# A change to a kernel

A Trainium2 kernel in Tile for eight cores. Each change is traced through the code before it is run; then its result is given, and at the end why.

## The inputs

From the reference program:

~~~python
kernel_name = 'mk_cond_seq_d2_seqx_r4_2e5cb8'
~~~

The reference program's inputs, by name, type and shape, before any split over the cores:

~~~text
x: bfloat16 [2, 1024, 256]
cond_2048: bfloat16 [2, 512]
mask_BxS_ff1: bfloat16 [2, 1024]
mask_BxSx1_fk1: bfloat16 [2, 1024, 1]
L0_cond_norm_w: bfloat16 [256]
L0_cond_norm_b: bfloat16 [256]
L0_cond_q_w: bfloat16 [256, 256]
L0_cond_q_b: bfloat16 [256]
L0_cond_k_w: bfloat16 [256, 256]
L0_cond_k_b: bfloat16 [256]
L0_cond_v_w: bfloat16 [256, 256]
L0_cond_v_b: bfloat16 [256]
L0_cond_emb_w: bfloat16 [512, 512]
L0_cond_emb_b: bfloat16 [512]
L0_cond_sb_norm_w: bfloat16 [256]
L0_cond_sb_norm_b: bfloat16 [256]
L0_cond_out_w: bfloat16 [256, 256]
L0_cond_out_b: bfloat16 [256]
L1_cond_ln_w: bfloat16 [256]
L1_cond_ln_b: bfloat16 [256]
L1_cond_Wq: bfloat16 [256, 256]
L1_cond_bq: bfloat16 [256]
L1_cond_Wk: bfloat16 [256, 256]
L1_cond_bk: bfloat16 [256]
L1_cond_Wv: bfloat16 [256, 256]
L1_cond_bv: bfloat16 [256]
L1_cond_W_emb: bfloat16 [512, 512]
L1_cond_b_emb: bfloat16 [512]
L1_cond_ln2_w: bfloat16 [256]
L1_cond_ln2_b: bfloat16 [256]
L1_cond_W_out: bfloat16 [256, 256]
L1_cond_b_out: bfloat16 [256]
~~~

## The kernel

This version passes the check below. Parts that the changes do not touch are left out, as marked.

~~~python
import math
from contextlib import ExitStack
import ml_dtypes
import numpy as np
from concourse import bass, mybir
from concourse.masks import make_identity
from concourse.kernels.custom_comms.operand import DstId, remote_transfer
from concourse.libnrt import PhysicalAddress, get_dma_mask_from_physical, logical_to_physical_core_id
AF = mybir.ActivationFunctionType
OP = mybir.AluOpType
AX = mybir.AxisListType
ET = mybir.EngineType
F32 = mybir.dt.float32
I32 = mybir.dt.int32
BF = mybir.dt.bfloat16
EPS = 1e-5
SHIFT = 24.0
GROUPS = [list(range(8))]
def input_shard_spec():
    return {
        "x": ("core_a", ("core_b", "hbm"), None),
        "cond_2048": ("core_a", None),
        "mask_BxS_ff1": ("core_a", None),
        "mask_BxSx1_fk1": ("core_a", None, None),
    }
def chip_of(arm):
    rank = arm.logical % 8
    phys = lambda r: logical_to_physical_core_id(arm.logical - rank + r, arm.node_id_4, trn_type="TRN2")
    assert phys(rank) == int(arm) % 128 and all(phys(r) // 8 == phys(rank) // 8 for r in range(8))
    return rank, phys(rank), phys
def run(*gens):
    res = [None] * len(gens)
    live = list(range(len(gens)))
    while live:
        for i in list(live):
            try:
                next(gens[i])
            except StopIteration as e:
                res[i] = e.value
                live.remove(i)
    return res
def stagger(first, second, extras, warm):
    order = [(0, 1), (1, 1), (0, 3), (1, 1), (3, 1), (0, 1), (1, 1), (0, 1), (1, 1), (0, 1), (2, 1), (1, 2), (0, 1), (2, 1), (1, 2)]
    gens = [first, second]
    for i, n in order:
        for _ in range(n):
            extras.pop(0)() if i == 2 else warm() if i == 3 else next(gens[i])
    return run(first, second)
def kernel(tc, ins, outs):
# ... lines 50 to 63 left out
    ):
        def bank(name, dt=F32):
            return psm.tile([128, 512] if dt == F32 else [128, 1024], dt, name=name, tag="m")
        def abank(name, dt=F32):
            return psa.tile([128, 512] if dt == F32 else [128, 1024], dt, name=name, tag="acc")
        def sbank(name, dt=F32):
            return pss.tile([128, 1024] if dt == F32 else [128, 2048], dt, name=name, tag="s")
        wq = wp.tile([128, 2, 256], BF, name="wq")
        wk = wp.tile([128, 2, 256], BF, name="wk")
        wv = wp.tile([128, 2, 256], BF, name="wv")
        ct = wp.tile([128, 8], BF, name="ct")
        pcv = lambda w: w.rearrange("(c p) n -> p c n", p=128)
        par, ind = ct[:, 0:4], ct[:, 4:8]
        identity = wp.tile([128, 128], BF, name="identity")
        make_identity(nc, identity[:])
        ident = identity[:]
        xq = wp.tile([128, 2, 256], BF, name="xq")
        nc.sync.dma_start(out=xq[:], in_=x[0].rearrange("(t p) d -> p t d", p=128))
        nc.scalar.dma_start(out=wk[:], in_=pcv(ins["L0_cond_k_w"][:, :]))
        rows1 = wp.tile([4, 128], BF, name="rows1")
        rowsq = wp.tile([2, 128], BF, name="rowsq")
# ... lines 85 to 89 left out
        rowsm = wp.tile([8, 128], BF, name="rowsm")
        nc.sync.dma_start(out=rowsm[:], in_=ins["mask_BxS_ff1"][0].rearrange("(r p) -> r p", p=128))
        kq = [wp.tile([128, 2, 2, 128], BF, name=f"kq{i}") for i in range(4)]
        vq = [wp.tile([128, 2, 16, 17], BF, name=f"vq{i}") for i in range(4)]
        kvx = ExitStack()
        cckv = kvx.enter_context(tc.collective(replica_groups=GROUPS, shared_outs=[t_[:] for t_ in kq[1:] + vq[1:]], sems=6, alternate_barrier_sems=True))
        def send_quarter(qs, sems):
            for arm in tc.SwitchCoreId([ET.Pool], n=256):
                rank, src, phys = chip_of(arm)
                taken, transfers = 0, []
                for i in range(1, 4):
                    r = (rank & 4) + ((rank - i) & 3)
                    free = get_dma_mask_from_physical(src, phys(r)) & ~taken
                    mask = sum(1 << e for e in [e for e in range(16) if free >> e & 1][:4])
                    taken |= mask
                    to = PhysicalAddress.from_phys(phys(r))
                    transfers.append(remote_transfer(dst_ids=[DstId(rid=to.rid, pnc=to.pnc)], dma_engine_mask=mask, remote_sem=sems[i - 1].sem, src=qs[0][:], dst=qs[i][:]))
                cckv.remote_dma_fused(transfers)
        pid_sp = nc.sync.partition_id()
        nc.sync.dma_start(out=wv[:], in_=pcv(ins["L0_cond_v_w"][:, :]))
        def brow(name):
            t = wp.tile([128, 256], BF, name="b_" + name)
            nc.sync.dma_start(out=t[:], in_=ins[name][:].partition_broadcast(128))
            return t
        vb = brow("L0_cond_v_b")
        rows2 = wp.tile([26, 128], BF, name="rows2")
        r = 0
        rix = {}
        for k, ap_ in [("cond", ins["cond_2048"][0])] + [(k, ins[k][:]) for k in [
                "L0_cond_emb_b", "L0_cond_sb_norm_w", "L0_cond_sb_norm_b",
                "L1_cond_ln_w", "L1_cond_ln_b", "L1_cond_bq", "L1_cond_b_emb", "L1_cond_ln2_w", "L1_cond_ln2_b"]]:
            n = ap_.shape[0] // 128
            nc.sync.dma_start(out=rows2[r:r + n, :], in_=ap_.rearrange("(c p) -> c p", p=128))
            rix[k] = r
            r += n
        m1row = wp.tile([2, 128], BF, name="m1row")
        nc.sync.dma_start(out=m1row[:], in_=ins["mask_BxSx1_fk1"][0, bass.ds((pid_sp & 3) * 256, 256), 0].rearrange("(t p) -> t p", p=128))
        def wload(name, nk):
            t = wp.tile([128, nk, ins[name].shape[1]], BF, name="w_" + name)
            nc.sync.dma_start(out=t[:], in_=pcv(ins[name][:, :]))
            return t
        wo0 = wload("L0_cond_out_w", 2)
        we0 = wload("L0_cond_emb_w", 4)
        ob0 = brow("L0_cond_out_b")
        wk1 = wload("L1_cond_Wk", 2)
        wv1 = wload("L1_cond_Wv", 2)
        we1 = wload("L1_cond_W_emb", 4)
        wq1 = wload("L1_cond_Wq", 2)
        bv1 = brow("L1_cond_bv")
        wo1 = wload("L1_cond_W_out", 2)
        bo1 = brow("L1_cond_b_out")
        zt = wp.tile([128, 512], BF, name="zt")
        nc.vector.memset(zt[:], 0.0)
        pid_v = nc.vector.partition_id()
        act0 = wp.tile([1, 1], F32, name="act0")
        nc.vector.memset(act0[:], 0.0)
        nc.scalar.activation(act0[:], act0[:], AF.Exp)
        v1 = wp.tile([128, 2, 8, 33], BF, name="v1")
        nc.gpsimd.memset(v1[:, :, :, 32:33], 1.0)
        mhalf = wp.tile([128, 2], F32, name="mhalf")
        nc.gpsimd.memset(mhalf[:], -0.5)
        ebase = wp.tile([128, 2], F32, name="ebase")
        nc.gpsimd.memset(ebase[:], math.e)
        def g_rstd(src, name, centre=None):
            s6 = ap.tile([128, 6], F32, name="s6_" + name, tag="s6", bufs=4)
            mv = ap.tile([128, 2], F32, name="mv_" + name, tag="mv", bufs=8)
            ve = ap.tile([128, 1], F32, name="ve_" + name, tag="ve", bufs=4)
            rs = ap.tile([128, 1], F32, name="rs_" + name, tag="rs", bufs=8)
            nc.vector.bn_stats(s6[:], src)
            yield
            nc.vector.bn_aggr(mv[:], s6[:])
            yield
            nc.vector.tensor_scalar(ve[:], mv[:, 1:2], EPS, None, OP.add)
            nc.gpsimd.tensor_tensor(rs[:], ve[:], mhalf[:, 0:1], OP.pow)
            if centre is not None:
                nc.vector.tensor_scalar(centre, src, mv[:, 0:1], None, OP.subtract)
            yield
            return mv[:, 0:1], rs[:]
        def g_diag(src, name):
            xc = ap.tile([128, 256], BF, name="xc_" + name, tag="xc", bufs=4)
            dg = ap.tile([128, 128], BF, name="dg_" + name, tag="dg", bufs=4)
            _, rs = yield from g_rstd(src, name, xc[:])
            nc.vector.tensor_scalar(dg[:], ident, rs, None, OP.mult)
            yield
            return xc, dg
        def g_norm(src, name):
            mean, rs = yield from g_rstd(src, name)
            xh = ap.tile([128, 256], BF, name="xh_" + name, tag="xh", bufs=6)
            nc.vector.tensor_scalar(xh[:], src, mean, rs, OP.subtract, OP.mult)
            yield
            return xh
        def warm(n, name, cols=512):
            w = sbank("warm" + name)
            for _ in range(n):
                nc.tensor.matmul(w[:, 0:cols], lhsT=zt[:, 0:128], rhs=zt[:, 0:cols], start=True, stop=True)
# ... lines 185 to 187 left out
        qp = wp.tile([128, 2, 2, 4, 128], BF, name="qp")
        parb = par.unsqueeze(2).to_broadcast([128, 4, 128])
        warm(7, "0")
        c1 = wp.tile([128, 4], F32, name="c1")
        c1q = wp.tile([128, 2], F32, name="c1q")
        pt = bank("pt_r1", BF)
        nc.tensor.transpose(pt[:, 0:4], rows1[:], ident[0:4, 0:4])
        warm(2, "1", 256)
        mcol = wp.tile([128, 2], F32, name="mcol")
        kw = wp.tile([128, 2], F32, name="kw")
        vbm = wp.tile([128, 2, 256], BF, name="vbm")
        xTo = [[wp.tile([128, 128], BF, name=f"xTo{t}{c}") for c in range(2)] for t in range(2)]
        def v_evac(m, pv):
            nc.vector.scalar_tensor_tensor(vq[0][:, m, :, 0:16], pv.rearrange("p (h d) -> p h d", h=16), mcol[:, m:m + 1], vbm[:, m, :].rearrange("p (h d) -> p h d", h=16), OP.mult, OP.add)
        def own_tp(t, xh, alloc, act):
            tp = [alloc(f"tpo{t}{c}", BF) for c in range(2)]
            for c in range(2):
                nc.tensor.transpose(tp[c][:, 0:128], xh[:, c * 128:c * 128 + 128], ident)
            if act:
                nc.scalar.activation(xTo[t][0][:], tp[0][:, 0:128], AF.Identity, bias=nb(0), scale=nw(0))
            else:
                nc.vector.tensor_scalar(xTo[t][0][:], tp[0][:, 0:128], nw(0), nb(0), OP.mult, OP.add)
            nc.scalar.activation(xTo[t][1][:], tp[1][:, 0:128], AF.Identity, bias=nb(1), scale=nw(1))
        def own_mm(t, c, w, p):
            for k in range(2):
                nc.tensor.matmul(p[:, 0:128], lhsT=w[:, k, c * 128:c * 128 + 128], rhs=xTo[t][k][:], start=k == 0, stop=k == 1)
        def own_qmm(t, c, alloc):
            pq = alloc(f"pqo{t}{c}")
            own_mm(t, c, wq, pq)
            return pq
        def own_qev(t, c, pq):
            nc.vector.scalar_tensor_tensor(qp[:, t, c], pq[:, 0:128].unsqueeze(1).to_broadcast([128, 4, 128]), qb(c), parb, OP.add, OP.mult)
        def own_vmm(t, alloc):
            pv = alloc(f"pvo{t}")
            for k in range(2):
                nc.tensor.matmul(pv[:, 0:256], lhsT=xTo[t][k][:], rhs=wv[:, k, :], start=k == 0, stop=k == 1)
            return pv
        def own_vev(t, pv):
            v_evac(t, pv[:, 0:256])
        def masks():
            pm = bank("pt_m", BF)
            nc.tensor.transpose(pm[:, 0:8], rowsm[:], ident[0:8, 0:8])
            return pm
        def masks1(pm):
            nc.vector.tensor_copy(mcol[:], pm[:, bass.ds((pid_v & 3) * 2, 2)])
        def masks2():
            nc.vector.tensor_tensor(mcol[:], mcol[:], kw[:], OP.mult)
            nc.vector.tensor_copy(vq[0][:, :, :, 16], kw[:].unsqueeze(2).to_broadcast([128, 2, 16]))
        def own_vbm(t):
            nc.vector.tensor_scalar(vbm[:, t, :], vb[:], mcol[:, t:t + 1], 0.0, OP.mult, OP.add)
        seq = [(p, t) for p, t in [(0, 0), (0, 1), (1, 0), (1, 1), (2, 0), (3, 0), (2, 1), (3, 1)]]
        units = [(t, 2 * p + ml, c) for p, t in seq for ml in range(2) for c in range(2)]
        NU = len(units)
# ... lines 241 to 243 left out
        def emit_s(k):
            t, m, c = units[k]
            s = sbank(f"s{k}").rearrange("p (j a n) -> p j a n", j=2, a=4)
            stile[k] = s
            for j in range(2):
                r = slice(64 * j, 64 * j + 64)
                nc.tensor.matmul(s[:, j], lhsT=kq[m // 2][r, c, m % 2, :], rhs=qp[r, t, c], start=True, stop=True)
        def emit_exp(k):
            s = stile.pop(k)
            pe = ap.tile([128, 8, 128], BF, name=f"p{k}", tag="pe", bufs=6)
            nc.scalar.activation(pe[:].rearrange("p a n -> p (a n)"), s.rearrange("p a b n -> p (a b n)"), AF.Exp, bias=-SHIFT)
            return pe
        def emit_pv(k, pe):
            t, m, c = units[k]
            if acc[t] is None:
                acc[t] = abank(f"acc{t}")
            seen[t] += 1
            for j in range(8):
                h = 8 * c + j
                nc.tensor.matmul(acc[t][:, 17 * h:17 * h + 17], lhsT=pe[:, j, :], rhs=vq[m // 2][:, m % 2, h, :], start=seen[t] == 1 and j == 0, stop=seen[t] >= 15, skip_group_check=True)
# ... lines 264 to 275 left out
        pk = sbank("pko00")
# ... lines 277 to 280 left out
        own_qev(0, 0, pq00)
        own_tp(1, xh1, abank, True)
        pk = bank("pko01")
        own_mm(0, 1, wk, pk)
        nc.scalar.activation(kq[0][:, 1, 0, :], pk[:, 0:128], AF.Copy)
        pq01 = own_qmm(0, 1, bank)
        emit_s(0)
        pm = masks()
        pko1 = [abank(f"pko1{c}") for c in range(2)]
        for c in range(2):
            own_mm(1, c, wk, pko1[c])
        pq10 = own_qmm(1, 0, bank)
        own_qev(0, 1, pq01)
        masks1(pm)
        nc.gpsimd.tensor_scalar(kw[:], mcol[:], -1.0, 1.0e6, OP.add, OP.mult)
        nc.gpsimd.tensor_tensor(kw[:], ebase[:], kw[:], OP.pow)
        emit_s(1)
        pv0 = own_vmm(0, bank)
        nc.vector.tensor_copy(kq[0][:, 0, 1, :], pko1[0][:, 0:128])
        nc.vector.tensor_copy(kq[0][:, 1, 1, :], pko1[1][:, 0:128])
        send_quarter(kq, cckv.sems[0:3])
        c2 = wp.tile([128, 28], F32, name="c2")
        c2c = lambda k, c: c2[:, rix[k] + c:rix[k] + c + 1]
        m1c = c2[:, 26:28]
        sc = wp.tile([128, 4], BF, name="sc")
        kmb = wp.tile([128, 2], F32, name="kmb")
        m1k = wp.tile([128, 2], F32, name="m1k")
        k1w = wp.tile([128, 2], F32, name="k1w")
        vbm1 = wp.tile([128, 2, 256], BF, name="vbm1")
        r0 = wp.tile([128, 2, 256], F32, name="r0")
        halves = [wp.tile([128, 4], F32, name=f"hf{i}") for i in range(2)]
        def g_cond():
            pt = bank("pt_r2", BF)
            nc.tensor.transpose(pt[:, 0:26], rows2[:], ident[0:26, 0:26])
            nc.tensor.transpose(pt[:, 26:28], m1row[:], ident[0:2, 0:2])
            nc.vector.tensor_copy(c2[:], pt[:, 0:28])
            yield
            ctn = wp.tile([128, 4], F32, name="ctn")
            cc0 = c2[:, rix["cond"]:rix["cond"] + 4]
            nc.scalar.activation(ctn[:], cc0, AF.Tanh, scale=0.5)
            nc.vector.scalar_tensor_tensor(ctn[:], ctn[:], 1.0, cc0, OP.add, OP.mult)
            nc.vector.tensor_scalar(sc[:], ctn[:], 0.5, None, OP.mult)
            nc.vector.tensor_scalar(kmb[:], m1c, -1.0, 1.0e6, OP.add, OP.mult)
            yield
            for li, (we, kb, kw_, kb2) in enumerate([(we0, "L0_cond_emb_b", "L0_cond_sb_norm_w", "L0_cond_sb_norm_b"), (we1, "L1_cond_b_emb", "L1_cond_ln2_w", "L1_cond_ln2_b")]):
                pe_ = bank("pe_" + kb)
                for j in range(4):
                    for k in range(4):
                        nc.tensor.matmul(pe_[:, j:j + 1], lhsT=we[:, k, j * 128:j * 128 + 128], rhs=sc[:, k:k + 1], start=k == 0, stop=k == 3)
                    if j < 3:
                        yield
                e = wp.tile([128, 4], F32, name="e_" + kb)
                f = 1.0 if li else 0.5
                nc.vector.tensor_tensor(e[:], pe_[:, 0:4], c2[:, rix[kb]:rix[kb] + 4], OP.add)
                g = wp.tile([128, 4], F32, name="g_" + kb)
                hf = halves[li]
                nc.gpsimd.tensor_scalar(g[:, 0:2], e[:, 0:2], f, f, OP.mult, OP.add)
                nc.gpsimd.tensor_scalar(g[:, 2:4], e[:, 2:4], f, 0.0, OP.mult, OP.add)
                nc.gpsimd.tensor_tensor(hf[:, 0:2], g[:, 0:2], c2[:, rix[kw_]:rix[kw_] + 2], OP.mult)
                nc.gpsimd.tensor_tensor(hf[:, 2:4], g[:, 0:2], c2[:, rix[kb2]:rix[kb2] + 2], OP.mult)
                nc.gpsimd.tensor_tensor(hf[:, 2:4], hf[:, 2:4], g[:, 2:4], OP.add)
                yield
        allg = [wp.tile([128, 8, 256], BF, name=f"allg{t}") for t in range(2)]
        r01 = wp.tile([128, 2, 256], F32, name="r01")
        mean256 = wp.tile([128, 128], BF, name="mean256")
        nc.gpsimd.memset(mean256[:], 1.0 / 256)
        blk = wp.tile([128, 128], BF, name="blk")
        lnbb = wp.tile([128, 2, 128], BF, name="lnbb")
        wsc = {w: wp.tile([128, 2, 256], BF, name=f"wsc{w}") for w in "kvq"}
        wfc = {w: wp.tile([128, 2, 256], BF, name=f"wfc{w}") for w in "kvq"}
        qb1 = wp.tile([128, 2], F32, name="qb1")
        bvf = wp.tile([128, 256], F32, name="bvf")
        def g_fold():
            for w, src in (("k", wk1), ("v", wv1), ("q", wq1)):
                for c in range(2):
                    nc.gpsimd.tensor_scalar(wsc[w][:, c, :], src[:, c, :], c2c("L1_cond_ln_w", c), 0.0, OP.mult, OP.add)
            for c in range(2):
                nc.gpsimd.tensor_copy(lnbb[:, c, :], c2c("L1_cond_ln_b", c).to_broadcast([128, 128]))
            nc.gpsimd.tensor_copy(blk[:].rearrange("p (i l) -> p i l", i=4), ind.unsqueeze(2).to_broadcast([128, 4, 32]))
            for t in range(2):
                nc.gpsimd.tensor_tensor(r0[:, t, :], xq[:, t, :], ob0[:], OP.add)
            for t in range(2):
                nc.gpsimd.tensor_tensor(r01[:, t, :], r0[:, t, :], bo1[:], OP.add)
            for t in range(2):
                nc.gpsimd.memset(allg[t][:], 0.0)
            yield
            def centre(w):
                pc = bank("pc_" + w)
                for c in range(2):
                    nc.tensor.matmul(pc[:, 0:256], lhsT=mean256[:], rhs=wsc[w][:, c, :], start=c == 0, stop=c == 1)
                nc.vector.tensor_tensor(wfc[w][:], wsc[w][:], pc[:, 0:256].unsqueeze(1).to_broadcast([128, 2, 256]), OP.subtract)
            for w in "kvq":
                centre(w)
                yield
            pb = bank("pb_v")
            for c in range(2):
                nc.tensor.matmul(pb[:, 0:256], lhsT=lnbb[:, c, :], rhs=wv1[:, c, :], start=c == 0, stop=c == 1)
            for c in range(2):
                for k in range(2):
                    nc.tensor.matmul(pb[:, 256 + c:257 + c], lhsT=wq1[:, k, c * 128:c * 128 + 128], rhs=lnbb[:, k, 0:1], start=k == 0, stop=k == 1)
            nc.vector.tensor_tensor(bvf[:], pb[:, 0:256], bv1[:], OP.add)
            nc.vector.tensor_tensor(qb1[:], pb[:, 256:258], c2[:, rix["L1_cond_bq"]:rix["L1_cond_bq"] + 2], OP.add)
            yield
        def g_tail(yv, rz, H, half, resid, wo, name, dt_out, hidden=False, silu=False):
            if rz is not None:
                dh = 256 // H
                yn = ap.tile([128, 256], F32, name="yn_" + name, tag="yn")
                nc.vector.tensor_tensor(yn[:].rearrange("p (h d) -> p h d", h=H), yv, rz.unsqueeze(2).to_broadcast([128, H, dh]), OP.mult)
                yv = yn[:]
                yield
            xc, dg = yield from g_diag(yv, name)
            if hidden:
                tp = bank("tp_" + name)
                v = [tp[:, 128 * c:128 * c + 128] for c in range(2)]
            else:
                v = [sbank(f"tp{c}_" + name)[:, 0:128] for c in range(2)]
            hs = ap.tile([128, 2, 128], BF, name="hs_" + name, tag="hs")
            for c in range(2):
                nc.tensor.matmul(v[c], lhsT=xc[:, c * 128:c * 128 + 128], rhs=dg[:], start=True, stop=True)
            yield
            if silu:
                for c in range(2):
                    nc.scalar.activation(hs[:, c], v[c], AF.Silu, bias=half[:, 2 + c:3 + c], scale=half[:, c:c + 1])
            elif hidden:
                th = ap.tile([128, 2, 128], F32, name="th_" + name, tag="th")
                u = ap.tile([128, 2, 128], F32, name="u_" + name, tag="u")
                for c in range(2):
                    nc.vector.tensor_scalar(u[:, c], v[c], half[:, c:c + 1], half[:, 2 + c:3 + c], OP.mult, OP.add)
                yield
                nc.scalar.activation(th[:], u[:], AF.Tanh)
                nc.vector.scalar_tensor_tensor(hs[:], th[:], 1.0, u[:], OP.add, OP.mult)
            else:
                th = ap.tile([128, 2, 128], F32, name="th_" + name, tag="th")
                u = ap.tile([128, 2, 128], F32, name="u_" + name, tag="u")
                nc.vector.tensor_scalar(u[:, 1], v[1], half[:, 1:2], half[:, 3:4], OP.mult, OP.add)
                nc.scalar.activation(th[:, 0], v[0], AF.Tanh, bias=half[:, 2:3], scale=half[:, 0:1])
                nc.scalar.activation(th[:, 1], v[1], AF.Tanh, bias=half[:, 3:4], scale=half[:, 1:2])
                nc.vector.tensor_scalar(u[:, 0], v[0], half[:, 0:1], half[:, 2:3], OP.mult, OP.add)
                yield
                for c in range(2):
                    nc.vector.scalar_tensor_tensor(hs[:, c], th[:, c], 1.0, u[:, c], OP.add, OP.mult)
            yield
            po = bank("po_" + name)
            for k in range(2):
                nc.tensor.matmul(po[:, 0:256], lhsT=hs[:, k, :], rhs=wo[:, k, :], start=k == 0, stop=k == 1)
            xo = ap.tile([128, 256], dt_out, name="xo_" + name, tag="xo_" + name)
            nc.vector.tensor_tensor(xo[:], po[:, 0:256], resid, OP.add)
            yield
            return xo, po
        rall = wp.tile([128, 50], F32, name="rall")
        def g_tail0(t, hidden):
            a = acc[t][:, 0:272].rearrange("p (h e) -> p h e", e=17)
            rz = rall[:, 16 * t:16 * t + 16]
            nc.vector.reciprocal(rz, a[:, :, 16])
            yield
            return (yield from g_tail(a[:, :, 0:16], rz, 16, halves[0], r0[:, t, :], wo0, f"t0{t}", BF, hidden))
        eqT = wp.tile([128, 2, 2, 128], BF, name="eqT")
        ek = wp.tile([128, 2, 256], BF, name="ek")
        r1 = wp.tile([128, 2, 256], F32, name="r1")
        rzq = rall[:, 32:48].rearrange("p (t h) -> p t h", t=2)
        attp = [None]
        x1 = [None, None]
        stat = [None, None]
        eq = {}
        def g_front(t):
            name = f"f{t}"
            x1b, po = x1[t]
            xt = ap.tile([128, 2, 128], BF, name="xr_" + name, tag="xr")
            if t == 0:
                tp = bank("tp_" + name, BF)
                for c in range(2):
                    nc.tensor.transpose(tp[:, 128 * c:128 * c + 128], x1b[:, c * 128:c * 128 + 128], ident)
                nc.vector.tensor_copy(xt[:].rearrange("p c n -> p (c n)"), tp[:, 0:256])
                resid1(0)
            else:
                tp = [sbank(f"tp{c}_" + name, BF) for c in range(2)]
                for c in range(2):
                    nc.tensor.transpose(tp[c][:, 0:128], x1b[:, c * 128:c * 128 + 128], ident)
                for c in range(2):
                    nc.scalar.activation(xt[:, c, :], tp[c][:, 0:128], AF.Copy)
            yield
            pk = bank("pk1_" + name)
            pv = sbank("pv1_" + name)
            for w, p in (("k", pk), ("v", pv)):
                for k in range(2):
                    nc.tensor.matmul(p[:, 0:256], lhsT=xt[:, k, :], rhs=wfc[w][:, k, :], start=k == 0, stop=k == 1)
            yield
            mean, rs = yield from g_rstd(x1b[:], name)
            nc.scalar.activation(ek[:, t, :], pk[:, 0:256], AF.Exp, bias=kmb[:, t:t + 1], scale=rs)
            yield
            stat[t] = ap.tile([128, 128], BF, name=f"dg_{name}", tag="dg", bufs=4)
            nc.vector.tensor_scalar(stat[t][:], ident, rs, None, OP.mult)
            nc.vector.scalar_tensor_tensor(v1[:, t, :, 0:32], pv[:, 0:256].rearrange("p (h d) -> p h d", h=8), rs, bvf[:].rearrange("p (h d) -> p h d", h=8), OP.mult, OP.add)
            yield
            for h in range(8):
                c, i = h // 4, h % 4
                nc.tensor.matmul(attp[0][32 * i:32 * i + 32, c * 33:c * 33 + 33], lhsT=ek[:, t, 32 * h:32 * h + 32], rhs=v1[:, t, h, :], start=t == 0 and c == 0, stop=t == 1, skip_group_check=True)
            yield
        def resid1(t):
            nc.vector.tensor_tensor(r1[:, t, :], x1[t][1][:, 0:256], r01[:, t, :], OP.add)
        def g_q1(t):
            x1b, po = x1[t]
            tp = bank(f"tq{t}")
            for c in range(2):
                nc.tensor.matmul(tp[:, 128 * c:128 * c + 128], lhsT=x1b[:, c * 128:c * 128 + 128], rhs=stat[t][:], start=True, stop=True)
            xt = ap.tile([128, 2, 128], BF, name=f"xtq{t}", tag="xtq")
            if t == 0:
                nc.scalar.activation(xt[:].rearrange("p c n -> p (c n)"), tp[:, 0:256], AF.Copy)
            else:
                nc.vector.tensor_copy(xt[:, 0], tp[:, 0:128])
                nc.scalar.activation(xt[:, 1], tp[:, 128:256], AF.Copy)
            yield
            pq = [bank(f"pq1_{t}")] * 2 if t == 0 else [bank(f"pq1_{t}{c}") for c in range(2)]
            for c in range(2):
                for k in range(2):
                    nc.tensor.matmul(pq[c][:, 128 * c:128 * c + 128], lhsT=wfc["q"][:, k, c * 128:c * 128 + 128], rhs=xt[:, k, :], start=k == 0, stop=k == 1)
            for c in range(2):
                nc.scalar.activation(eqT[:, c, t, :], pq[c][:, 128 * c:128 * c + 128], AF.Exp, bias=qb1[:, c:c + 1])
            yield
        def g_qz(t):
            zb = sbank(f"zb{t}")
            for c in range(2):
                nc.tensor.matmul(zb[:, 128 * c:128 * c + 128], lhsT=blk[:], rhs=eqT[:, c, t, :], start=True, stop=True)
            for c in range(2):
                nc.tensor.matmul(zb[:, 512 + 4 * c:512 + 4 * c + 4], lhsT=eqT[:, c, t, :], rhs=ind, start=True, stop=True)
            yield
            rz = ap.tile([128, 2, 128], F32, name=f"rzb{t}", tag="rzb")
            nc.vector.reciprocal(rz[:].rearrange("p c n -> p (c n)"), zb[:, 0:256])
            yield
            nc.vector.tensor_tensor(eqT[:, :, t, :], eqT[:, :, t, :], rz[:], OP.mult)
            nc.vector.reciprocal(rzq[:, t, :], zb[:, 512:520])
            yield
        def g_a():
            x1[0] = yield from g_tail0(0, True)
            yield from g_front(0)
        plan = {}
        def put(k0, g, n):
            for i in range(n):
                plan.setdefault(k0 + i, []).append(g)
        gc, gw = g_cond(), g_fold()
        order = [(10, gc), (12, gc), (13, gc), (14, gc), (15, gc), (16, gc), (12, gw), (17, gw), (18, gw), (19, gw), (20, gw)]
        order += [(21, gc), (22, gc), (24, gc), (25, gc)]
        for k, g in order:
            put(k, g, 1)
        def fill(t, n):
            for o, w in ((272, 240), (272, 64))[:n]:
                nc.tensor.matmul(acc[t][:, o:o + w], lhsT=zt[:, 0:128], rhs=zt[:, 0:w], start=False, stop=False, skip_group_check=True)
        def pfill(tile, n, first=False):
            for i in range(n):
                nc.tensor.matmul(tile[:, 256:512], lhsT=zt[:, 0:128], rhs=zt[:, 0:256], start=first and i == 0, stop=False, skip_group_check=True)
        def wfill(n):
            if wf[1] is None:
                wf[1] = bank("wf1")
            for _ in range(n):
                nc.tensor.matmul(wf[1][:, 0:256], lhsT=zt[:, 0:128], rhs=zt[:, 0:256], start=True, stop=True)
        def step(g, n=1):
            for _ in range(n):
                next(g)
        ga = None
        wf = [None, None]
        pes = {}
        pvs = {0: [], 1: [], 2: [0], 3: [1], 4: [2], 5: [3], 6: [4], 7: [5], 8: [6, 7], 9: [8], 10: [9], 11: [10, 11]}
        for k in range(NU):
# ... lines 544 to 569 left out
            if k < 23:
                for g in plan.get(k, []):
                    next(g, None)
            if k == 23:
                ga = g_a()
            if k == 31:
                attp[0] = abank("attp")
                pfill(attp[0], 1, True)
            if k >= 23:
                step(ga, {23: 3, 24: 2, 25: 1, 26: 1, 27: 1, 28: 1, 29: 1, 30: 2, 31: 2}.get(k, 0))
                for g in plan.get(k, []):
                    next(g, None)
            if k == 28:
                step(ga)
            for _ in range({1: 2, 3: 1}.get(k, 0)):
                if wf[0] is None:
                    wf[0] = bank("wf")
                nc.tensor.matmul(wf[0][:], lhsT=zt[:, 0:128], rhs=zt[:], start=True, stop=True)
            if 2 <= k <= 23 and k not in (3, 8, 11, 17, 18, 19, 20, 22) or 24 <= k <= 29:
                fill(1 if k > 10 else 0, 1 if 19 < k < 24 else 2)
        def g_b():
            x1[1] = yield from g_tail0(1, False)
            yield from g_front(1)
        gb = g_b()
        gq = [g_q1, g_q1]
        gz = [g_qz(0), g_qz(1)]
        def merge(order):
            for w in order.split():
                i, n = w[0], int(w[1:])
                if i == "f":
                    pfill(attp[0], n)
                elif i == "z":
                    step(gz[0], n)
                elif i in "qs":
                    t = i == "s"
                    if gq[t] is g_q1:
                        gq[t] = g_q1(int(t))
                    step(gq[t], n)
                else:
                    step(ga if i == "a" else gb, n)
        merge("f6 b2 a1 b3 f5 a1 a1 f2 b2 b1 q1 f4 b1 f2 b1 q1 b3 f2 z1 b2 z1 z1 f4 b2 s1 b1")
        att = wp.tile([128, 66], F32, name="att")
        nc.vector.tensor_copy(att[:], attp[0][:, 0:66])
        every = wp.tile([128, 4, 66], F32, name="every")
        with tc.collective(replica_groups=GROUPS, shared_outs=[every[:]], sems=1, alternate_barrier_sems=True) as cc:
            for arm in tc.SwitchCoreId([ET.Pool], n=256):
                rank, src, phys = chip_of(arm)
# ... lines 617 to 622 left out
                    transfers.append(remote_transfer(dst_ids=[DstId(rid=to.rid, pnc=to.pnc)], dma_engine_mask=mask, remote_sem=cc.sems[0].sem, src=att[:], dst=every[:, rank & 3, :]))
                cc.remote_dma_fused(transfers)
            cc.wait_inc(cc.sems[0], 16, acquire=[every[:]])
        merge("f3 s1 f5")
        resid1(1)
        step(gz[1])
        nc.scalar.activation(act0[:], act0[:], AF.Silu)
        step(gz[1])
        asum = wp.tile([128, 2, 33], F32, name="asum")
        zs = wp.tile([128, 2], F32, name="zs")
        nc.vector.tensor_reduce(zs[:], every[:].rearrange("p s (c e) -> p c e s", c=2)[:, :, 32, :], axis=AX.X, op=OP.add)
        nc.vector.tensor_reduce(asum[:].rearrange("p a b -> p (a b)"), every[:].rearrange("p s f -> p f s"), axis=AX.X, op=OP.add)
        rk = rall[:, 48:50]
        nc.vector.reciprocal(rk, zs[:])
        abd = wp.tile([128, 2, 128], BF, name="abd")
        indb = ind.unsqueeze(2).to_broadcast([128, 4, 32])
        def make_abd(asum, rk):
            for c in range(2):
                nc.vector.scalar_tensor_tensor(abd[:, c, :].rearrange("p (i l) -> p i l", i=4), asum[:, c, 0:32].unsqueeze(1).to_broadcast([128, 4, 32]), rk[:, c:c + 1], indb, OP.mult, OP.mult)
        make_abd(asum, rk)
        step(gz[1])
        fl = wp.tile([1, 1], F32, name="fl")
        fall = wp.tile([1, 8, 1], F32, name="fall")
        fint = wp.tile([1, 1], I32, name="fint")
        onec = wp.tile([128, 1], BF, name="onec")
        nc.gpsimd.memset(onec[:], 1.0)
        cl = wp.tile([128, 50], F32, name="cl")
        ok = wp.tile([128, 50], F32, name="ok")
        nc.gpsimd.tensor_scalar(cl[:], rall[:], 1e-30, 1e20, OP.max, OP.min)
        def flag0():
            nc.vector.tensor_tensor(ok[:], cl[:], rall[:], OP.is_equal)
        def flag():
            okm = wp.tile([128, 1], BF, name="okm")
            nc.vector.tensor_reduce(okm[:], ok[:], axis=AX.X, op=OP.min)
            pf = abank("pf")
            nc.tensor.matmul(pf[0:1, 0:1], lhsT=okm[:], rhs=onec[:], start=True, stop=True)
            nc.scalar.activation(fl[:], pf[0:1, 0:1], AF.Copy)
            with tc.collective(replica_groups=GROUPS, shared_outs=[fall[:]], sems=1, alternate_barrier_sems=True) as cc:
                inc = cc.remote_dma_broadcast_einops(fall[:], fl[:], remote_sem=cc.sems[0], repeat="R p f -> S p R f")
                cc.wait_inc(cc.sems[0], inc, acquire=[fall[:]])
        of = out.rearrange("b s d -> (b s) d").rearrange("(r t p) d -> t p r d", t=2, p=128)
        py = [None, None]
        def g_out(t, pre="t"):
            py[t] = abank(f"py{pre}{t}")
            for c in range(2):
                nc.tensor.matmul(py[t][:, c * 128:c * 128 + 128], lhsT=eqT[:, c, t, :], rhs=abd[:, c, :], start=True, stop=True)
            yield
            yv = py[t][:, 0:256]
            xo = yield from g_tail(yv.rearrange("p (h d) -> p h d", h=8) if pre == "s" else yv, rzq[:, t, :] if pre == "s" else None, 8, halves[1], r1[:, t, :], wo1, f"{pre}1{t}", BF, silu=True)
            return xo[0]
        def slow():
            pl = pid_v & 4
            onesr = wp.tile([1, 128], BF, name="onesr")
            nc.vector.memset(onesr[:], 1.0)
            mrow = wp.tile([128, 4, 256], BF, name="s_mrow")
            for i in range(4):
                nc.sync.dma_start(out=mrow[:, i, :], in_=ins["mask_BxS_ff1"][0, bass.ds(((pid_sp + i) & 3) * 256, 256)].partition_broadcast(128))
            m1b = wp.tile([128, 256], BF, name="s_m1b")
            nc.sync.dma_start(out=m1b[:], in_=ins["mask_BxSx1_fk1"][0, bass.ds((pid_sp & 3) * 256, 256), 0].partition_broadcast(128))
            bqb = brow("L1_cond_bq")
            mb = wp.tile([128, 1024], F32, name="s_mb")
            nc.vector.tensor_scalar(mb[:], mrow[:].rearrange("p a b -> p (a b)"), -1.0, 1.0e6, OP.add, OP.mult)
            mb1 = wp.tile([128, 256], F32, name="s_mb1")
            nc.vector.tensor_scalar(mb1[:], m1b[:], -1.0, 1.0e6, OP.add, OP.mult)
            kk = wp.tile([128, 2, 256], F32, name="s_kk")
            x1s = []
            for t in range(2):
                nc.gpsimd.tensor_scalar(vbm1[:, t, :], bv1[:], m1c[:, t:t + 1], 0.0, OP.mult, OP.add)
            for t in range(2):
                sacc = abank(f"s_acc{t}")
                z = ap.tile([128, 16], F32, name=f"s_z{t}", tag="s_z")
                for h in range(16):
                    c, j = h // 8, (h % 8) // 4
                    r = slice(64 * j, 64 * j + 64)
                    ps = sbank(f"s_s{t}{h}")
                    for g in range(4):
                        nc.tensor.matmul(ps[:, 256 * g:256 * g + 256], lhsT=qp[r, t, c, h % 4, :], rhs=kq[g][r, c, :, :], start=True, stop=True)
                    sm = ap.tile([128, 1024], F32, name=f"s_m{t}{h}", tag="s_m")
                    nc.vector.tensor_tensor(sm[:], ps[:], mb[:], OP.add)
                    mx = ap.tile([128, 1], F32, name=f"s_x{t}{h}", tag="s_x")
                    nc.vector.tensor_reduce(mx[:], sm[:], axis=AX.X, op=OP.max)
                    nc.vector.tensor_scalar(mx[:], mx[:], -1.0, None, OP.mult)
                    pe = ap.tile([128, 1024], BF, name=f"s_p{t}{h}", tag="s_p")
# ... lines 706 to 709 left out
                    pT = ap.tile([128, 8, 128], BF, name=f"s_pT{t}{h}", tag="s_pT")
# ... lines 711 to 713 left out
                rz = ap.tile([128, 16], F32, name=f"s_rz{t}", tag="s_rz")
                nc.vector.reciprocal(rz[:], z[:])
                x1s.append(run(g_tail(sacc[:, 0:256].rearrange("p (h e) -> p h e", e=16), rz[:], 16, halves[0], r0[:, t, :], wo0, f"s0{t}", F32, True))[0][0])
                xh = run(g_norm(x1s[t][:], f"s_f{t}"))[0]
                xt = [ap.tile([128, 128], BF, name=f"s_xt{t}{c}", tag=f"s_xt{c}") for c in range(2)]
                for c in range(2):
                    tp = bank(f"s_tp{t}{c}", BF)
                    nc.tensor.transpose(tp[:, 0:128], xh[:, c * 128:c * 128 + 128], ident)
                    nc.vector.tensor_scalar(xt[c][:], tp[:, 0:128], c2c("L1_cond_ln_w", c), c2c("L1_cond_ln_b", c), OP.mult, OP.add)
                for c in range(2):
                    pk = bank(f"s_pk{t}{c}")
                    for k in range(2):
                        nc.tensor.matmul(pk[:, 0:128], lhsT=wk1[:, k, c * 128:c * 128 + 128], rhs=xt[k][:], start=k == 0, stop=k == 1)
                    nc.vector.tensor_tensor(kk[:, c, 128 * t:128 * t + 128], pk[:, 0:128], mb1[:, 128 * t:128 * t + 128], OP.add)
                pv = bank(f"s_pv{t}")
                for k in range(2):
                    nc.tensor.matmul(pv[:, 0:256], lhsT=xt[k][:], rhs=wv1[:, k, :], start=k == 0, stop=k == 1)
                nc.vector.scalar_tensor_tensor(v1[:, t, :, 0:32], pv[:, 0:256].rearrange("p (h d) -> p h d", h=8), m1c[:, t:t + 1], vbm1[:, t, :].rearrange("p (h d) -> p h d", h=8), OP.mult, OP.add)
                pq = bank(f"s_pq{t}")
                for k in range(2):
                    nc.tensor.matmul(pq[:, 0:256], lhsT=xt[k][:], rhs=wq1[:, k, :], start=k == 0, stop=k == 1)
                q = ap.tile([128, 8, 32], F32, name=f"s_q{t}", tag="s_q")
                nc.vector.tensor_tensor(q[:].rearrange("p h d -> p (h d)"), pq[:, 0:256], bqb[:], OP.add)
                qm = ap.tile([128, 8], F32, name=f"s_qm{t}", tag="s_qm")
                nc.vector.tensor_reduce(qm[:], q[:], axis=AX.X, op=OP.max)
                nc.vector.tensor_tensor(q[:], q[:], qm[:].unsqueeze(2).to_broadcast([128, 8, 32]), OP.subtract)
                eq = ap.tile([128, 256], BF, name=f"s_eq{t}", tag="s_eq")
                nc.scalar.activation(eq[:], q[:].rearrange("p h d -> p (h d)"), AF.Exp)
                nc.vector.tensor_reduce(qm[:], eq[:].rearrange("p (h d) -> p h d", h=8), axis=AX.X, op=OP.add)
                nc.vector.reciprocal(rzq[:, t, :], qm[:])
                for c in range(2):
                    tp = bank(f"s_tq{t}{c}", BF)
                    nc.tensor.transpose(tp[:, 0:128], eq[:, c * 128:c * 128 + 128], ident)
                    nc.vector.tensor_copy(eqT[:, c, t, :], tp[:, 0:128])
                nc.gpsimd.tensor_tensor(r1[:, t, :], x1s[t][:], bo1[:], OP.add)
            def exchange(dst, src):
                with tc.collective(replica_groups=GROUPS, shared_outs=[dst[:]], sems=1) as cc:
                    inc = cc.remote_dma_broadcast_einops(dst[:], src[:], remote_sem=cc.sems[0], repeat="R p f -> S p R f")
                    cc.wait_inc(cc.sems[0], inc, acquire=[dst[:]])
            km = wp.tile([128, 2], F32, name="s_km")
            nc.vector.tensor_reduce(km[:], kk[:], axis=AX.X, op=OP.max)
            kma = wp.tile([128, 8, 2], F32, name="s_kma")
            exchange(kma, km)
            kmx = wp.tile([128, 2], F32, name="s_kmx")
            nc.vector.tensor_reduce(kmx[:], kma[:, bass.ds(pl, 4), :].rearrange("p s f -> p f s"), axis=AX.X, op=OP.max)
            nc.vector.tensor_scalar(kmx[:], kmx[:], -1.0, None, OP.mult)
            ekT = wp.tile([128, 2, 256], BF, name="s_ekT")
# ... lines 761 to 771 left out
            sats = wp.tile([128, 66], F32, name="s_ats")
            nc.vector.tensor_copy(sats[:], sat[:, 0:66])
            sata = wp.tile([128, 8, 66], F32, name="s_ata")
            exchange(sata, sats)
            ss = wp.tile([128, 2, 33], F32, name="s_ss")
            nc.vector.tensor_reduce(ss[:].rearrange("p a b -> p (a b)"), sata[:, bass.ds(pl, 4), :].rearrange("p s f -> p f s"), axis=AX.X, op=OP.add)
            srk = wp.tile([128, 2], F32, name="s_rk")
# ... lines 779 to 781 left out
            sg = [wp.tile([128, 8, 256], BF, name=f"s_g{t}") for t in range(2)]
# ... lines 783 to 799 left out
        ftot = wp.tile([1, 1], F32, name="ftot")
# ... lines 801 to 806 left out
~~~

## The check

Each version is built for the chip and then run in the instruction-level simulator with its race detector on. The run must end, and the outputs must be finite and agree with the reference within bounds. A version can fail by a data race, a semaphore race, a deadlock, NaN or inf, wrong values, a read of memory that it has not written, or a refusal by the build. The simulator fills memory that was never written with NaN and refuses most reads of bytes that still belong to an earlier tile. Tile gives a tile its slot at its first write; tiles of one tag take their slots in the order in which the code first writes them, while other ready work may be reordered; a deadlock over slots is found when the kernel is built.

## Change 1, to the kernel above

~~~diff
--- before.py
+++ after.py
@@ -112,12 +112,12 @@
             nc.sync.dma_start(out=t[:], in_=ins[name][:].partition_broadcast(128))
             return t
         vb = brow("L0_cond_v_b")
-        rows2 = wp.tile([26, 128], BF, name="rows2")
+        rows2 = wp.tile([24, 128], BF, name="rows2")
         r = 0
         rix = {}
         for k, ap_ in [("cond", ins["cond_2048"][0])] + [(k, ins[k][:]) for k in [
                 "L0_cond_emb_b", "L0_cond_sb_norm_w", "L0_cond_sb_norm_b",
-                "L1_cond_ln_w", "L1_cond_ln_b", "L1_cond_bq", "L1_cond_b_emb", "L1_cond_ln2_w", "L1_cond_ln2_b"]]:
+                "L1_cond_ln_w", "L1_cond_ln_b", "L1_cond_b_emb", "L1_cond_ln2_w", "L1_cond_ln2_b"]]:
             n = ap_.shape[0] // 128
             nc.sync.dma_start(out=rows2[r:r + n, :], in_=ap_.rearrange("(c p) -> c p", p=128))
             rix[k] = r
@@ -136,6 +136,7 @@
         we1 = wload("L1_cond_W_emb", 4)
         wq1 = wload("L1_cond_Wq", 2)
         bv1 = brow("L1_cond_bv")
+        bq1 = brow("L1_cond_bq")
         wo1 = wload("L1_cond_W_out", 2)
         bo1 = brow("L1_cond_b_out")
         zt = wp.tile([128, 512], BF, name="zt")
@@ -299,9 +300,9 @@
         nc.vector.tensor_copy(kq[0][:, 0, 1, :], pko1[0][:, 0:128])
         nc.vector.tensor_copy(kq[0][:, 1, 1, :], pko1[1][:, 0:128])
         send_quarter(kq, cckv.sems[0:3])
-        c2 = wp.tile([128, 28], F32, name="c2")
+        c2 = wp.tile([128, 26], F32, name="c2")
         c2c = lambda k, c: c2[:, rix[k] + c:rix[k] + c + 1]
-        m1c = c2[:, 26:28]
+        m1c = c2[:, 24:26]
         sc = wp.tile([128, 4], BF, name="sc")
         kmb = wp.tile([128, 2], F32, name="kmb")
         m1k = wp.tile([128, 2], F32, name="m1k")
@@ -311,9 +312,9 @@
         halves = [wp.tile([128, 4], F32, name=f"hf{i}") for i in range(2)]
         def g_cond():
             pt = bank("pt_r2", BF)
-            nc.tensor.transpose(pt[:, 0:26], rows2[:], ident[0:26, 0:26])
-            nc.tensor.transpose(pt[:, 26:28], m1row[:], ident[0:2, 0:2])
-            nc.vector.tensor_copy(c2[:], pt[:, 0:28])
+            nc.tensor.transpose(pt[:, 0:24], rows2[:], ident[0:24, 0:24])
+            nc.tensor.transpose(pt[:, 24:26], m1row[:], ident[0:2, 0:2])
+            nc.vector.tensor_copy(c2[:], pt[:, 0:26])
             yield
             ctn = wp.tile([128, 4], F32, name="ctn")
             cc0 = c2[:, rix["cond"]:rix["cond"] + 4]
@@ -348,7 +349,7 @@
         lnbb = wp.tile([128, 2, 128], BF, name="lnbb")
         wsc = {w: wp.tile([128, 2, 256], BF, name=f"wsc{w}") for w in "kvq"}
         wfc = {w: wp.tile([128, 2, 256], BF, name=f"wfc{w}") for w in "kvq"}
-        qb1 = wp.tile([128, 2], F32, name="qb1")
+        bqf = wp.tile([128, 256], F32, name="bqf")
         bvf = wp.tile([128, 256], F32, name="bvf")
         def g_fold():
             for w, src in (("k", wk1), ("v", wv1), ("q", wq1)):
@@ -372,15 +373,12 @@
             for w in "kvq":
                 centre(w)
                 yield
-            pb = bank("pb_v")
-            for c in range(2):
-                nc.tensor.matmul(pb[:, 0:256], lhsT=lnbb[:, c, :], rhs=wv1[:, c, :], start=c == 0, stop=c == 1)
-            for c in range(2):
-                for k in range(2):
-                    nc.tensor.matmul(pb[:, 256 + c:257 + c], lhsT=wq1[:, k, c * 128:c * 128 + 128], rhs=lnbb[:, k, 0:1], start=k == 0, stop=k == 1)
-            nc.vector.tensor_tensor(bvf[:], pb[:, 0:256], bv1[:], OP.add)
-            nc.vector.tensor_tensor(qb1[:], pb[:, 256:258], c2[:, rix["L1_cond_bq"]:rix["L1_cond_bq"] + 2], OP.add)
-            yield
+            for bf, w, b in ((bvf, wv1, bv1), (bqf, wq1, bq1)):
+                pb = bank("pb_" + bf.name)
+                for c in range(2):
+                    nc.tensor.matmul(pb[:, 0:256], lhsT=lnbb[:, c, :], rhs=w[:, c, :], start=c == 0, stop=c == 1)
+                nc.vector.tensor_tensor(bf[:], pb[:, 0:256], b[:], OP.add)
+                yield
         def g_tail(yv, rz, H, half, resid, wo, name, dt_out, hidden=False, silu=False):
             if rz is not None:
                 dh = 256 // H
@@ -461,15 +459,14 @@
             yield
             pk = bank("pk1_" + name)
             pv = sbank("pv1_" + name)
-            for w, p in (("k", pk), ("v", pv)):
+            for w, p in (("k", pk[:, 0:256]), ("v", pv[:, 0:256]), ("q", pv[:, 512:768])):
                 for k in range(2):
-                    nc.tensor.matmul(p[:, 0:256], lhsT=xt[:, k, :], rhs=wfc[w][:, k, :], start=k == 0, stop=k == 1)
+                    nc.tensor.matmul(p, lhsT=xt[:, k, :], rhs=wfc[w][:, k, :], start=k == 0, stop=k == 1)
             yield
             mean, rs = yield from g_rstd(x1b[:], name)
+            stat[t] = rs, pv
             nc.scalar.activation(ek[:, t, :], pk[:, 0:256], AF.Exp, bias=kmb[:, t:t + 1], scale=rs)
             yield
-            stat[t] = ap.tile([128, 128], BF, name=f"dg_{name}", tag="dg", bufs=4)
-            nc.vector.tensor_scalar(stat[t][:], ident, rs, None, OP.mult)
             nc.vector.scalar_tensor_tensor(v1[:, t, :, 0:32], pv[:, 0:256].rearrange("p (h d) -> p h d", h=8), rs, bvf[:].rearrange("p (h d) -> p h d", h=8), OP.mult, OP.add)
             yield
             for h in range(8):
@@ -480,35 +477,23 @@
             nc.vector.tensor_tensor(r1[:, t, :], x1[t][1][:, 0:256], r01[:, t, :], OP.add)
         def g_q1(t):
             x1b, po = x1[t]
-            tp = bank(f"tq{t}")
+            q = ap.tile([128, 8, 32], F32, name=f"q{t}", tag="q")
+            flat = q[:].rearrange("p h d -> p (h d)")
+            nc.vector.scalar_tensor_tensor(flat, stat[t][1][:, 512:768], stat[t][0], bqf[:], OP.mult, OP.add)
+            yield
+            e = ap.tile([128, 8, 32], BF, name=f"eq{t}", tag="eq")
+            nc.scalar.activation(e[:].rearrange("p h d -> p (h d)"), flat, AF.Exp)
+            yield
+            z = ap.tile([128, 8], F32, name=f"qz{t}", tag="qz")
+            nc.vector.tensor_reduce(z[:], e[:], axis=AX.X, op=OP.add)
+            nc.vector.reciprocal(rzq[:, t, :], z[:])
+            yield
+            nc.vector.tensor_tensor(e[:], e[:], rzq[:, t, :].unsqueeze(2).to_broadcast([128, 8, 32]), OP.mult)
+            tp = (bank if t else abank)(f"tq{t}", BF)
             for c in range(2):
-                nc.tensor.matmul(tp[:, 128 * c:128 * c + 128], lhsT=x1b[:, c * 128:c * 128 + 128], rhs=stat[t][:], start=True, stop=True)
-            xt = ap.tile([128, 2, 128], BF, name=f"xtq{t}", tag="xtq")
-            if t == 0:
-                nc.scalar.activation(xt[:].rearrange("p c n -> p (c n)"), tp[:, 0:256], AF.Copy)
-            else:
-                nc.vector.tensor_copy(xt[:, 0], tp[:, 0:128])
-                nc.scalar.activation(xt[:, 1], tp[:, 128:256], AF.Copy)
-            yield
-            pq = [bank(f"pq1_{t}")] * 2 if t == 0 else [bank(f"pq1_{t}{c}") for c in range(2)]
-            for c in range(2):
-                for k in range(2):
-                    nc.tensor.matmul(pq[c][:, 128 * c:128 * c + 128], lhsT=wfc["q"][:, k, c * 128:c * 128 + 128], rhs=xt[:, k, :], start=k == 0, stop=k == 1)
-            for c in range(2):
-                nc.scalar.activation(eqT[:, c, t, :], pq[c][:, 128 * c:128 * c + 128], AF.Exp, bias=qb1[:, c:c + 1])
-            yield
-        def g_qz(t):
-            zb = sbank(f"zb{t}")
-            for c in range(2):
-                nc.tensor.matmul(zb[:, 128 * c:128 * c + 128], lhsT=blk[:], rhs=eqT[:, c, t, :], start=True, stop=True)
-            for c in range(2):
-                nc.tensor.matmul(zb[:, 512 + 4 * c:512 + 4 * c + 4], lhsT=eqT[:, c, t, :], rhs=ind, start=True, stop=True)
-            yield
-            rz = ap.tile([128, 2, 128], F32, name=f"rzb{t}", tag="rzb")
-            nc.vector.reciprocal(rz[:].rearrange("p c n -> p (c n)"), zb[:, 0:256])
-            yield
-            nc.vector.tensor_tensor(eqT[:, :, t, :], eqT[:, :, t, :], rz[:], OP.mult)
-            nc.vector.reciprocal(rzq[:, t, :], zb[:, 512:520])
+                nc.tensor.transpose(tp[:, 128 * c:128 * c + 128], e[:, 4 * c:4 * c + 4, :].rearrange("p h d -> p (h d)"), ident)
+            yield
+            nc.scalar.activation(eqT[:, :, t, :], tp[:, 0:256].rearrange("p (c n) -> p c n", c=2), AF.Copy)
             yield
         def g_a():
             x1[0] = yield from g_tail0(0, True)
@@ -518,8 +503,8 @@
             for i in range(n):
                 plan.setdefault(k0 + i, []).append(g)
         gc, gw = g_cond(), g_fold()
-        order = [(10, gc), (12, gc), (13, gc), (14, gc), (15, gc), (16, gc), (12, gw), (17, gw), (18, gw), (19, gw), (20, gw)]
-        order += [(21, gc), (22, gc), (24, gc), (25, gc)]
+        order = [(10, gc), (12, gc), (13, gc), (14, gc), (15, gc), (16, gc), (12, gw), (17, gw), (18, gw), (19, gw), (20, gw), (21, gw)]
+        order += [(22, gc), (23, gc), (24, gc), (25, gc)]
         for k, g in order:
             put(k, g, 1)
         def fill(t, n):
@@ -585,21 +570,18 @@
                 if wf[0] is None:
                     wf[0] = bank("wf")
                 nc.tensor.matmul(wf[0][:], lhsT=zt[:, 0:128], rhs=zt[:], start=True, stop=True)
-            if 2 <= k <= 23 and k not in (3, 8, 11, 17, 18, 19, 20, 22) or 24 <= k <= 29:
+            if 2 <= k <= 23 and k not in (3, 8, 11, 17, 18, 19, 20, 21) or 24 <= k <= 29:
                 fill(1 if k > 10 else 0, 1 if 19 < k < 24 else 2)
         def g_b():
             x1[1] = yield from g_tail0(1, False)
             yield from g_front(1)
         gb = g_b()
         gq = [g_q1, g_q1]
-        gz = [g_qz(0), g_qz(1)]
         def merge(order):
             for w in order.split():
                 i, n = w[0], int(w[1:])
                 if i == "f":
                     pfill(attp[0], n)
-                elif i == "z":
-                    step(gz[0], n)
                 elif i in "qs":
                     t = i == "s"
                     if gq[t] is g_q1:
@@ -607,7 +589,7 @@
                     step(gq[t], n)
                 else:
                     step(ga if i == "a" else gb, n)
-        merge("f6 b2 a1 b3 f5 a1 a1 f2 b2 b1 q1 f4 b1 f2 b1 q1 b3 f2 z1 b2 z1 z1 f4 b2 s1 b1")
+        merge("f6 b2 a1 b3 f5 a1 q1 a1 f2 b2 b1 q1 f4 b1 q1 f2 b1 b3 q1 f2 b2 q1 f4 b2 s1 b1")
         att = wp.tile([128, 66], F32, name="att")
         nc.vector.tensor_copy(att[:], attp[0][:, 0:66])
         every = wp.tile([128, 4, 66], F32, name="every")
@@ -623,11 +605,10 @@
                     transfers.append(remote_transfer(dst_ids=[DstId(rid=to.rid, pnc=to.pnc)], dma_engine_mask=mask, remote_sem=cc.sems[0].sem, src=att[:], dst=every[:, rank & 3, :]))
                 cc.remote_dma_fused(transfers)
             cc.wait_inc(cc.sems[0], 16, acquire=[every[:]])
-        merge("f3 s1 f5")
+        merge("f2 s1")
         resid1(1)
-        step(gz[1])
+        merge("s1 f2 s1 f4 s1 f2")
         nc.scalar.activation(act0[:], act0[:], AF.Silu)
-        step(gz[1])
         asum = wp.tile([128, 2, 33], F32, name="asum")
         zs = wp.tile([128, 2], F32, name="zs")
         nc.vector.tensor_reduce(zs[:], every[:].rearrange("p s (c e) -> p c e s", c=2)[:, :, 32, :], axis=AX.X, op=OP.add)
@@ -640,7 +621,6 @@
             for c in range(2):
                 nc.vector.scalar_tensor_tensor(abd[:, c, :].rearrange("p (i l) -> p i l", i=4), asum[:, c, 0:32].unsqueeze(1).to_broadcast([128, 4, 32]), rk[:, c:c + 1], indb, OP.mult, OP.mult)
         make_abd(asum, rk)
-        step(gz[1])
         fl = wp.tile([1, 1], F32, name="fl")
         fall = wp.tile([1, 8, 1], F32, name="fall")
         fint = wp.tile([1, 1], I32, name="fint")
@@ -679,7 +659,6 @@
                 nc.sync.dma_start(out=mrow[:, i, :], in_=ins["mask_BxS_ff1"][0, bass.ds(((pid_sp + i) & 3) * 256, 256)].partition_broadcast(128))
             m1b = wp.tile([128, 256], BF, name="s_m1b")
             nc.sync.dma_start(out=m1b[:], in_=ins["mask_BxSx1_fk1"][0, bass.ds((pid_sp & 3) * 256, 256), 0].partition_broadcast(128))
-            bqb = brow("L1_cond_bq")
             mb = wp.tile([128, 1024], F32, name="s_mb")
             nc.vector.tensor_scalar(mb[:], mrow[:].rearrange("p a b -> p (a b)"), -1.0, 1.0e6, OP.add, OP.mult)
             mb1 = wp.tile([128, 256], F32, name="s_mb1")
@@ -733,7 +712,7 @@
                 for k in range(2):
                     nc.tensor.matmul(pq[:, 0:256], lhsT=xt[k][:], rhs=wq1[:, k, :], start=k == 0, stop=k == 1)
                 q = ap.tile([128, 8, 32], F32, name=f"s_q{t}", tag="s_q")
-                nc.vector.tensor_tensor(q[:].rearrange("p h d -> p (h d)"), pq[:, 0:256], bqb[:], OP.add)
+                nc.vector.tensor_tensor(q[:].rearrange("p h d -> p (h d)"), pq[:, 0:256], bq1[:], OP.add)
                 qm = ap.tile([128, 8], F32, name=f"s_qm{t}", tag="s_qm")
                 nc.vector.tensor_reduce(qm[:], q[:], axis=AX.X, op=OP.max)
                 nc.vector.tensor_tensor(q[:], q[:], qm[:].unsqueeze(2).to_broadcast([128, 8, 32]), OP.subtract)
~~~

### Trace

1. The hunks in the diff's order.
- `rows2` 26 to 24 rows, with `L1_cond_bq` leaving the list and `rix`.
- `bq1 = brow("L1_cond_bq")` is added.
- `c2` 28 to 26 columns; `m1c` moves to 24:26.
- `g_cond` transposes go to `pt[:, 0:24]` and `pt[:, 24:26]`.
- `qb1` [128,2] becomes `bqf` [128,256] F32.
- `g_fold` gets two `pb_` banks and two yields.
- `g_front` adds the q product in `pv[:, 512:768]`; `stat[t]` becomes `(rs, pv)`.
- `g_q1` is rewritten with tags q, eq, qz and one PSUM tile; `g_qz` is gone.
- Plan keys, the fill exclusion, the `merge` strings and the `gz` steps change.
- `slow` reads `bq1` in place of its own `bqb`.

2. Row counts. The list is cond 4, emb_b 4, sb_norm_w 2, sb_norm_b 2, ln_w 2, ln_b 2, b_emb 4, ln2_w 2, ln2_b 2, which is 24. cond is 4 because `rix["cond"] + 4` is read, and each emb_b is 4 by the same kind of read. The mask columns follow at 24 and 25, and `c2` is copied from `pt[:, 0:28-2]`, all 26 written. Are the bf16 transpose writes aligned? They start at bytes 0 and 48, with even counts 24 and 2. The Trainium skill (PSUM) says a 2-byte transpose writes pairs as words, and every pair here is an aligned word. No printed reader of `rix["L1_cond_bq"]` remains.

3. `bqf`. For `(bqf, wq1, bq1)`: `lnbb[:, c, :]` is ln_b broadcast over 128 columns, so `pb` holds ln_b @ Wq in every row, and `bq1` adds the bias. It equals the old `qb1` laid along the free dimension. `lnbb` is written in the first `gw` step at k=12, after `c2` at k=10. The sum has one PSUM and one SBUF input, legal on VectorE. `bf.name` requires a name attribute on a tile; every tile is made with `name=`, but no printed line reads such an attribute. This stays a small doubt.

4. Yields. `g_fold`: 1 + 3 + 2 = 6, against keys 12, 17, 18, 19, 20, 21. `g_cond`: 2 + 4 + 4 = 10, against 10, 12 to 16, then 22 to 25. At 23 the `k < 23` branch is off and the `k >= 23` branch steps the plan once. Do banks of tag m overlap badly? The second `pe_` bank is held from k=22 to 25; `ga` first takes an m bank in its step 7. The steps of `ga` accumulate 3, 5, 6, 7 at k=23 to 26, so that bank comes at k=26, after the release. `pb_bqf` at 21 closes before `pe_` opens at 22.

5. The fill change. At k=22 `fill(1, 1)` writes `acc[1][:, 272:512]` with start=False and zeros; `acc[1]` exists since units 4 to 7 have t=1. The read columns 0:272 are untouched.

6. The q product. `pv` is an sbank of 1024 fp32, so column 512 is byte 2048, the next bank. Its start=True clears only that bank, so v's sum in 0:256 survives. Output 256 columns, within one bank. The product uses `wfc["q"]`, written at the fourth `gw` step, k=19, before `ga` step 12 at k=30.

7. How long is `pv` held, and can tag s deadlock? `ga` runs 15 steps in the loop (…29:11, 30:13, 31:15). `merge`: a1 is step 16 and sets `stat[0]`, the next a1 is 17 and reads v, then q1 reads `stat[0][1][:, 512:768]`. Before that q1 only `b2` and `b3` ran, `gb` steps 1 to 5, none with an sbank. `gb` step 7, which writes two sbanks `tp0`, `tp1`, comes in the `b2` after that q1. So `pv1_f0` has its last reader earlier in the code than the next two sbanks. Steps 11 and 12 of `gb` write `tp0_f1`, `tp1_f1`, then `pv1_f1`; the transposes are copied out at step 11. No sbank is requested between `pv1_f1` and its reader s1. Two slots suffice.

8. `gb` count: 2, 5, 7, 8, 9, 10, 13, 15, 17, then 18. `stat[1]` is set in step 16, and s1 follows step 17. Defined before use. Total 18 equals its yields (10 in the tail, 8 in the front), so no StopIteration.

9. `g_q1` yields 5: q product scaled, exp, sums, transposes, copy. The q tokens number 5 in the string. s tokens: 1, then `f2 s1`, then three, 5. `eqT` for both t is complete before `g_out`.

10. Tag acc. `tq0` is an abank written at q step 4. Live then: `attp`. `acc0` was needed until `ga` step 2, `acc1` until `gb` step 2 (`yn` reads it); both are earlier. With two slots `tq0` takes `acc1`'s. It is freed by q step 5. Later `pfill(attp[0])` writes columns 256:512 after `att` was copied from 0:66; the last f2 precedes any later abank. No cycle. If the pool has more slots this only eases.

11. Tag m after the loop. `po_t01` (step 10) lives until `resid1(1)`; `pk1_f1` (step 12) until step 16. Keeping `tq0` out of m avoids a third live tile. `tq1` is taken at s step 4, after `resid1(1)`. Closed.

12. Operands of `g_q1`. `scalar_tensor_tensor` takes one PSUM tensor, a [128,1] fp32 scalar and SBUF `bqf`: legal. `tensor_reduce` writes fp32 `z`. `rzq` is written by reciprocal and read in the next product; Tile's dependency tracking orders them. Transposes are bf16 in, bf16 out, 128 columns at bytes 0 and 256. ScalarE reads bf16 PSUM, any dtype allowed. `e[:, 4*c:4*c+4, :]` is features 128c to 128c+127, so transposed chunk c matches the old `eqT[:, c, t, :]`.

13. Values. Old: exp(wfc_q^T (x1 rs) + qb1), normalised by the sum over each 32. New: exp(rs (x1 wfc_q) + bqf), summed over the last axis of [8, 32]. The same function, with one less bf16 rounding of x. Still no maximum subtraction, as with the old exp, so no new overflow. `rall[:, 32:48]` is fully written before `cl` reads `rall`.

14. `slow`: partly left out; the printed use of `bq1` has the same shape and contents as `bqb`, and the tile name `b_L1_cond_bq` is now made once. `m1c` is read at its new place. SBUF grows by a few KiB per partition, less the removed tiles.

15. Forecast: a pass. The riskiest new access is the q read of `pv` held across generators, closed by the `q1` placed before the `b2` that reaches `gb` step 7. Residual doubts are `bf.name` and the omitted pool sizes.

Verdict before the run: it passes the check (chance of passing: 89 in 100).

### Result

The version passed the check.

## Why change 1 passed

A near version deadlocked:

~~~text
concourse.bass_interp.DeadlockException: Deadlock detected!
Tile tq0_1553 (needed by I-1554, InstMatmult from kernel.py::494) is waiting for a slot of tag 'm' of pool 'psm' (bufs=2); all of that tag's slots are held by pk1_f1_1539, po_t01_1527.
If the tiles on a line above must be live at the same time, raise bufs= for their tag or give some of them another tag.
Core 0, ins I-1555, InstMatmult from kernel.py::494 deadlocked waiting for instruction I-1554, InstMatmult from kernel.py::494 to start in instruction I-1555
Core 0, ins I-1556, InstMatmult from kernel.py::515 deadlocked waiting for instruction I-1555, InstMatmult from kernel.py::494 to start in instruction I-1556
[cut]
~~~

From that version to this one:

~~~diff
--- before.py
+++ after.py
@@ -490,5 +490,5 @@
             yield
             nc.vector.tensor_tensor(e[:], e[:], rzq[:, t, :].unsqueeze(2).to_broadcast([128, 8, 32]), OP.mult)
-            tp = bank(f"tq{t}", BF)
+            tp = (bank if t else abank)(f"tq{t}", BF)
             for c in range(2):
                 nc.tensor.transpose(tp[:, 128 * c:128 * c + 128], e[:, 4 * c:4 * c + 4, :].rearrange("p h d -> p (h d)"), ident)
~~~

The tightest place is where `tq0` is first written. It comes in the fourth `q1`, after `gb` step 13. By then `po_t01` (step 10) and `pk1_f1` (step 12) occupy pool `psm`, tag `m`. `po_t01` is kept for `resid1(1)`, and `pk1_f1` for the `ek` exponential in step 16, both later in the code.

The message gives `bufs=2` for that tag, and names `tq0_1553` waiting while `pk1_f1_1539` and `po_t01_1527` hold the slots. Only the allocation line differs, and in the near version it was `bank(f"tq{t}", BF)`. Why step 16 could not run and free `pk1_f1` is cut off. Likely the engine order closes the cycle: the message shows two later matmuls stuck behind I-1554, and the copy from `tq0` stands ahead of the `ek` exponential on ScalarE.

Here `(bank if t else abank)` puts `tq0` under tag `acc`. `acc[0]` was last read in `ga` step 2 and `acc[1]` in `gb` step 2, so only `attp` is live there. `tq1` may stay in `m`, since its write follows `resid1(1)`. The rule comes from the message: a tile waits until a slot of its tag is released. The q product is safe too: `pv[:, 512:768]` lies in the bank after v's sum, and the Trainium skill (PSUM) limits a start flag's clearing to its own bank.

On a chip. No chip run of this version is shown, and a pass in the simulator leaves that open.

The trace in hindsight. The forecast was right. Step 11 decided it: it named both holders, `po_t01` and `pk1_f1`, and said "Keeping tq0 out of m avoids a third live tile", which is what the near version's message reports. Step 10 supplied the other half, the free `acc` slot. Recounted, `gb` reaches 13 before the fourth `q1`, and 18 in all. The pass settles the `bf.name` doubt of step 3 and the unprinted pool sizes for this build; steps 7 and 10 assumed two slots for `s` and `acc`, which no printed line gives. Step 14 rested on a partly left-out `slow` and an unsummed SBUF estimate.

To carry over. When a change moves a generator's PSUM tile in an interleaved schedule, list which tiles of its tag are live at its first write and where each one's last reader stands. If the tag's slots are all held by tiles read only later, check whether another tag has a slot already released.
